# A change to a kernel

A Trainium2 kernel in raw Bass. Each change is traced through the code before it is run; then its result is given, and at the end why.

## The inputs

The reference program's inputs, by name, type and shape:

~~~text
x: float32 [100000, 32]
src: int32 [25000]
dst: int32 [25000]
edge_attr_10: float32 [25000, 10]
edge_attr_3: float32 [25000, 3]
edge_weight: float32 [25000]
L0_gnn_W1: float32 [10, 16]
L0_gnn_W2: float32 [16, 896]
L1_gnn_Wq: float32 [4, 32, 32]
L1_gnn_Wk: float32 [4, 32, 32]
L1_gnn_Wv: float32 [4, 32, 32]
L1_gnn_Wout: float32 [32, 32]
~~~

## The kernel

This version passes the check below. Parts that the changes do not touch are left out, as marked.

~~~python
import numpy as np
import concourse.bass as bass
from concourse import mybir
from contextlib import ExitStack
F32 = mybir.dt.float32
I32 = mybir.dt.int32
BF16 = mybir.dt.bfloat16
F16 = mybir.dt.float16
ALU = mybir.AluOpType
ACT = mybir.ActivationFunctionType
AX = mybir.AxisListType.X
P = 128
FEAT = 32
EMB = 10
HID = 16
MOUT = 8
# ... lines 17 to 19 left out
ROW_GAIN = 4096.0
# ... lines 21 to 23 left out
BIG = float(1 << 20)
FAR = 1.0e30
STEP_FAR = 200.0
def build_gnn(nc, x, src, dst, attr10, attr3, weight, W1, W2, Wq, Wk, Wv, Wout, out):
    N = x.shape[0]
    E = src.shape[0]
    GA = 7
    T = -(-E // P)
    T = -(-T // (4 * GA)) * (4 * GA)
    TAIL = E - (P - 1) * T
    NG = T // GA
    SC = 4 * MOUT
    VU = 2 * MOUT
    OG = 3 * MOUT
    OUTS = 2 * OG
# ... lines 39 to 48 left out
    FIRST = 3
# ... lines 50 to 53 left out
    DR = -(-RPP // NG)
    ND = NG
    DLAST = RPP - (ND - 1) * DR
    DREM = N - DP * RPP
    assert 0 < TAIL <= T and NG % 2 == 0 and GA % 2 == 1 and NCH % 2 == 1 and T % GA == 0 and 0 < DLAST < DR and DREM <= DP and HEADS == 4
    assert N <= 4 * 25600 and TURNS * GA == CH * NCH and TURNS * 2 == UNITS + 1
    HALF = T // 2
    CT = 14
    NCHUNK = T // CT
    PAIRS = CT // 2
    assert NCHUNK * CT == T and CT % 2 == 0 and HALF <= P and 2 * T <= 512
    NONE_ROW = P * T
# ... lines 66 to 85 stand in the diff
    F1 = FEAT + 1
    ctx = ExitStack()
    with ctx:
        def sb(name, shape, dt=F32):
            return ctx.enter_context(nc.sbuf_tensor(name, shape, dt))
        def pb(name, cols=512):
            return ctx.enter_context(nc.psum_tensor(name, [P, cols], F32))
        def sem(name):
            return ctx.enter_context(nc.semaphore(name))
        def part(area, at, *dims, parts=P):
            n = int(np.prod(dims))
            v = area[0:parts, at:at + n]
            names = "abcd"[:len(dims)]
            return v.rearrange(f"p ({' '.join(names)}) -> p {' '.join(names)}", **dict(zip(names, dims))) \
                if len(dims) > 1 else v
        idx_s = sb("src_index", [P, T], I32)
        idx_d = sb("dst_index", [P, T], I32)
        ridx = sb("sum_row_index", [P, T], I32)
        sidx = sb("scatter_index", [P, T], I32)
        fixidx = sb("fix_index", [P, 1], I32)
        rowidx = sb("first_row_index", [P, 1], I32)
# ... lines 107 to 113 left out
        edge_i = sb("edge_i", [P, 2], I32)
        edge_f = sb("edge_f", [P, 2])
        crossing = sb("crossing", [P, 3, FEAT])
        first_dst = sb("first_dst", [P, 1])
        row_base = sb("row_base", [P, 1], I32)
        row_basef = sb("row_basef", [P, 2])
        no_row_i = sb("zero_row_index", [P, 1], I32)
        no_row = sb("zero_row_index_f", [P, 2])
        xs = sb("x_rows", [P, T, 2, FEAT])
        run = sb("run", [P, T, FEAT])
        agg = sb("agg_or_stacks", [P, T * FEAT])
        h1d_area = sb("h1d_or_products", [P, T * FEAT])
        run_flat = run[:, :, :].rearrange("p t f -> p (t f)")
        aggr = part(agg, 0, T, FEAT)
        h1d = part(h1d_area, 0, T, FEAT)
        turned_area = sb("stack_turned", [P, 2 * HEADS * F1 * (GA + 1)])
        at = 0
        n = (GA * UNITS + 1) * SLOTS * VU // 2
        stack = part(agg, at, n).bitcast(F16)
# ... lines 133 to 135 left out
        assert n <= 2 * HEADS * F1 * (GA + 1)
        stackT = [part(agg, at, n, parts=KU).bitcast(F16).rearrange("c (u e) -> c u e", e=P),
                  part(turned_area, 0, n, parts=KU).bitcast(F16).rearrange("c (u e) -> c u e", e=P)]
        at += n
        cen = part(agg, at, NR, FEAT)
        at += NR * FEAT
        sqr = part(agg, at, NR, FEAT)
        at += NR * FEAT
        hrow = part(agg, at, GA, UNITS, VU)
# ... lines 145 to 150 stand in the diff
        prod = part(h1d_area, 0, 2 * GA, HID, OG)
        at = 2 * GA * HID * OG
# ... lines 153 to 156 left out
        assert at <= T * FEAT
# ... lines 158 to 162 left out
        hid = sb("hid", [P, 2, GA, HID])
# ... lines 164 to 167 left out
        at = 0
# ... lines 169 to 176 left out
        assert at <= 16 * T
        at = 0
# ... lines 179 to 207 left out
        at += 1
        end_rows = part(run_flat, at, 2, HEADS, FEAT)
# ... lines 210 to 217 stand in the diff
        dhi = sb("dst_steps_high", [P, T], F16)
        dlo = sb("dst_steps_low", [P, T], F16)
# ... lines 220 to 227 stand in the diff
        dsqr = sb("dsqr", [P, DR, FEAT])
        dstat = sb("dstat", [P, 4, DR])
# ... lines 230 to 241 left out
        w1bd = sb("w1bd", [GA * EMB, GA * HID])
        w_s = sb("w2_of_scalars", [KU, HID, OG], F16)
        w_v = sb("w2_of_vectors", [KU, HID, 2 * MOUT], F16)
# ... lines 245 to 247 left out
        stat_d = part(late, CT * P // 2, 4, T)
# ... lines 249 to 258 left out
        at = 0
        dst_i = part(run_flat, at, T).bitcast(I32)
        at += T
        dprev_i = part(run_flat, at, T).bitcast(I32)
# ... lines 263 to 265 left out
        dstep_i = part(run_flat, at, T).bitcast(I32)
        at += T
        dpart_i = part(run_flat, at, T).bitcast(I32)
# ... lines 269 to 289 left out
        assert at <= T * FEAT
        at = 0
        w2s = part(h1d_area, at, HID, OG, parts=SC)
        at += HID * OG
        w2d = part(h1d_area, at, HID, MOUT, parts=VU)
        at += HID * MOUT
        w2e = part(h1d_area, at, HID, MOUT, parts=VU)
        at += HID * MOUT
        w2v = part(h1d_area, at, HID, MOUT, parts=VU)
        at += HID * MOUT
        w2s_part = part(h1d_area, at, 2 * HID * OG // 2, parts=SC).bitcast(F16).rearrange(
            "p (a j o) -> p a j o", a=2, o=OG)
        at += 2 * HID * OG // 2
        w2v_part = part(h1d_area, at, 2 * HID * MOUT // 2, parts=VU).bitcast(F16).rearrange(
            "p (a j o) -> p a j o", a=2, o=MOUT)
        at += 2 * HID * MOUT // 2
        zero_row = part(h1d_area, at, FEAT)
        at += FEAT
        assert at <= 2 * GA * HID * OG
        small = pb("small")
        turn = [pb("turnA"), pb("turnB")]
        tens = [pb("tens0", 1024), pb("tens1", 1024)]
        sums = pb("sums")
# ... lines 313 to 318 stand in the diff
        dsum_p = part(small, at, DR, parts=DP)
        at += DR
        drec_p = part(small, at, DR, parts=DP)
        at += DR
        src_sum = part(small, at, GA)
# ... lines 324 to 330 stand in the diff
        out_rows = turn[1][:, 0:GA * FEAT]
        head_sum = turn[1][:, 2 * P:2 * P + HEADS * F1]
# ... lines 333 to 383 left out
        s_sumA = sem("first_tiles_summed")
# ... lines 385 to 393 left out
        s_embS = sem("emb_on_sbuf")
        s_hps = sem("hidden_product_ready")
        s_hid = sem("hidden_ready")
# ... lines 397 to 403 left out
        s_firsts = sem("first_run_sums_gathered")
# ... lines 405 to 409 left out
        s_fixd = sem("fix_rows_scattered")
        s_back = sem("running_sums_reloaded")
# ... lines 412 to 417 stand in the diff
        s_dc = sem("dst_centred")
        s_dq = sem("dst_squared")
# ... lines 420 to 455 left out
        def past(g, n):
            return g > n
        def fits(g):
            return g < NG
# ... lines 460 to 471 left out
        def _(sp):
            sp.wait_ge(s_pad, 1)
            edge_loads(sp, dst_i, dst, s_dst)
            edge_loads(sp, idx_s, src, s_src)
            sp.wait_ge(s_padf, 1)
# ... lines 477 to 480 left out
            sp.dma_start(edge_i[1:P, 0:1], border, allow_slow_non_contiguous=True).then_inc(s_borders, 16)
            border = dst[T:(P - 1) * T].rearrange("(p n) -> p n", n=T)[:, 0:1]
            sp.dma_start(edge_i[0:P - 2, 1:2], border, allow_slow_non_contiguous=True).then_inc(s_borders, 16)
# ... lines 484 to 490 left out
            def rows_of(d):
                return DLAST if d == ND - 1 else DR
            def slice_of(rows, d, n):
                return rows[:, d * (DR * FEAT):(d * DR + n) * FEAT]
            def load(d):
                n = rows_of(d)
                if d > 1:
                    sp.wait_ge(s_dout[d % 2], d // 2 * 16)
                sp.dma_start(xin[0:DP, d % 2, 0:n, :].rearrange("p r f -> p (r f)"), slice_of(xrows, d, n)
                             ).then_inc(s_xl[d % 2], 16)
                if n == DLAST:
                    sp.dma_start(xin[0:DREM, d % 2, DLAST, :], x[DP * RPP:N, :]).then_inc(s_xl[d % 2], 16)
            def store(d):
                n = rows_of(d)
                sp.wait_ge(s_ddone, d + 1)
                sp.dma_start(slice_of(orows, d, n), xin[0:DP, d % 2, 0:n, :].rearrange("p r f -> p (r f)")
                             ).then_inc(s_dout[d % 2], 16)
                if n == DLAST:
                    sp.dma_start(out[DP * RPP:N, :], xin[0:DREM, d % 2, DLAST, :]).then_inc(s_dout[d % 2], 16)
            def store_runs(i):
                a, b = MARKS[i] * GA, MARKS[i + 1] * GA
                sp.wait_ge(s_runc, MARKS[i + 1])
                sp.dma_start(rs_rows[:, a:b], run[:, a:b]).then_inc(s_rs, 16)
            load(0)
            load(1)
            sp.wait_ge(s_zero, 1)
            sp.dma_start(rs[NONE_ROW:NONE_ROW + P, :], zero_row).then_inc(s_zeroD, 16)
            sp.wait_ge(s_srcS, 1)
            for a in range(2):
                sp.dma_start(src_cols[a * HALF:(a + 1) * HALF, :], src_turned[:, a, :]).then_inc(s_srcD, 16)
            sp.wait_ge(s_srcD, 32)
            src_flat = src_cols.rearrange("(o t) e -> o (t e)", o=1)
            def spread_src(c):
                rows = src_flat[:, c * (CT * P):(c + 1) * (CT * P)]
                sp.dma_start(vb[:, :], rows.to_broadcast([P, CT * P])).then_inc(s_vb, 16)
            spread_src(0)
            sp.wait_ge(s_w2p, 1)
            for place, which in enumerate((0, 1, 0)):
                for u in range(2):
                    rows = slice((u * SLOTS + place) * VU, (u * SLOTS + place + 1) * VU)
                    sp.dma_start(w_s[rows, :, :], w2s_part[u * VU:(u + 1) * VU, which]).then_inc(s_w2, 16)
                    sp.dma_start(w_v[rows, :, u * MOUT:(u + 1) * MOUT], w2v_part[:, which]).then_inc(s_w2, 16)
            for g, d in SLICE1.items():
                store(d)
# ... lines 535 to 554 stand in the diff
                for d in slices_of(j):
                    store(d)
                    if d + 2 < ND:
                        load(d + 2)
            sp.wait_ge(s_dout[0], 16 * (ND // 2))
            sp.wait_ge(s_dout[1], 16 * (ND // 2 + 1))
        @block.gpsimd
        def _(pool):
# ... lines 563 to 570 left out
            def paced(t):
                if t == 10:
                    pool.wait_ge(s_gsb, 1)
                elif t == 11:
                    pool.wait_ge(s_w2p, 1)
                elif t == 12:
                    pool.wait_ge(s_cen, 1)
                elif t == 13:
                    pool.wait_ge(s_h, 1)
                elif t == 14:
                    pool.wait_ge(s_hi, 1)
                elif t == 15:
                    pool.wait_ge(s_lo, 1)
                elif 15 < t < 19:
                    pool.wait_ge(s_turned, t - 15)
                elif t == 19:
                    pool.wait_ge(s_tens, 1)
                elif t >= 20:
# ... lines 589 to 610 left out
            for t in range(T):
                c, i = t // CT, t % CT
                if i == 0:
                    pool.wait_ge(s_ridx, c + 1)
# ... lines 615 to 624 left out
            pool.wait_ge(s_dout[0], 16 * (ND // 2))
            pool.wait_ge(s_dout[1], 16 * (ND // 2 + 1))
# ... lines 627 to 635 left out
        def _(act):
# ... lines 637 to 662 left out
            nc.scalar.activation(gu[:, 1, :], sums[0:FEAT, P:2 * P], ACT.Copy,
                                 scale=1.0 / HEADS).then_inc(s_gsb, 1)
# ... lines 665 to 673 left out
            def deviation(n):
                act.wait_ge(s_var, n + 1)
                nc.scalar.activation(stat[:, 2, :], stat[:, 1, :], ACT.Sqrt, bias=eps_row[:, 0:1],
                                     scale=1.0 / (FEAT * ROW_GAIN ** 2)).then_inc(s_std, 1)
            def dense_square(d):
                act.wait_ge(s_dcen, d + 1)
                nc.scalar.activation(dsqr[0:DP], dcen[0:DP], ACT.Square).then_inc(s_dsq, 1)
            def dense_deviation(d):
                act.wait_ge(s_dvar, d + 1)
                nc.scalar.activation(dstat[0:DP, 2, :], dstat[0:DP, 1, :], ACT.Sqrt, bias=eps[0:DP, 0:1],
                                     scale=1.0 / FEAT).then_inc(s_dstd, 1)
            def stage_emb(n):
                nc.scalar.copy(embB[:], cols(emb, n)).then_inc(s_embB, 1)
            def take_emb(n):
                act.wait_ge(s_embT, n + 1)
                nc.scalar.copy(embT[:], small[0:GA * EMB, 0:P]).then_inc(s_embS, 1)
            def hidden(n, b):
                act.wait_ge(s_hps, n + 1)
                if past(n, 1):
                    act.wait_ge(s_tfree, (n - 1) * NDV)
                nc.scalar.activation(hid[:, b].rearrange("p t j -> p (t j)"), small[:, P:P + GA * HID], ACT.Relu,
                                     scale=hid_gain[:, 0:1]).then_inc(s_hid, 1)
# ... lines 696 to 703 left out
            def multiply(g, b, t):
                act.wait_ge(s_tens, g * GA + (t + 1))
                if past(g, 0):
                    if t < FIRST:
# ... lines 708 to 711 left out
                for j in range(HID):
                    last = nc.scalar.activation(prod[:, 2 * t:2 * t + 2, j, :], bank[:, :, j * OG:(j + 1) * OG],
                                                ACT.Copy, scale=hid[:, b, t, j:j + 1])
                last.then_inc(s_tact, 1)
            def flags(g, b):
                if past(g, 1):
                    act.wait_ge(s_run, g - 1)
                nc.scalar.copy(sameT[:, b, :, 1:], cols(same, g)[:, None, :].to_broadcast([P, FEAT, GA])
                               ).then_inc(s_same, 1)
# ... lines 721 to 726 stand in the diff
            act.wait_ge(s_flags, 1)
            stage_emb(0)
# ... lines 729 to 736 left out
            dense_square(0)
# ... lines 738 to 740 left out
            dense_deviation(0)
            def group(k, b):
                g = k * 2 + b
                next1, next2 = fits(g + 1), fits(g + 2)
# ... lines 745 to 750 left out
                    first_parts(g + 1)
                if next2:
# ... lines 753 to 758 stand in the diff
                    hidden(g + 1, 1 - b)
                    turned(g + 1, 1 - b, range(1))
# ... lines 761 to 766 stand in the diff
                    dense_deviation(SLICE1[g])
                if past(g, 0):
# ... lines 769 to 782 left out
            gates(NG - 1)
            keep_run(NG - 1, 1)
            def compare(c, pairs):
# ... lines 786 to 803 stand in the diff
                nc.scalar.activation(cols(h1d, j, BW), cols(h1d, j, BW), ACT.Relu).then_inc(s_dq, 1)
            def dst_deviation(j):
# ... lines 806 to 820 stand in the diff
                    act.wait_ge(s_bv, g - 1)
                nc.scalar.activation(q1s[:, b], c1s[:, b], ACT.Square)
                nc.scalar.activation(cols(aggr, g), c1s[:, b], ACT.Relu).then_inc(s_bq, 1)
            def src_deviation(g):
                act.wait_ge(s_bv, g + 1)
                nc.scalar.activation(cols(stat_d[:, 3, :], g), cols(stat_d[:, 3, :], g), ACT.Sqrt, bias=eps[:, 0:1],
                                     scale=1.0 / FEAT).then_inc(s_bd, 1)
            def take_turned(g, b):
                act.wait_ge(s_hdT, g + 1)
                if past(g, 1):
# ... lines 831 to 844 left out
            def first_segments(g, b):
                act.wait_ge(s_num, g + 1)
                for t in range(GA):
                    last = nc.scalar.activation(
                        head_rows[:, t, :], numer[:, b, :, 1 + t], ACT.Copy,
                        scale=last_of_first[:, g * GA + t:g * GA + t + 1])
                last.then_inc(s_hb, 1)
            def take_out(g):
                act.wait_ge(s_osum, g + 1)
                nc.scalar.copy(cols(aggr, g).rearrange("p t f -> p (t f)"), out_rows).then_inc(s_orow, 1)
                if fits(g + 1):
                    nc.scalar.copy(head_rows[:, GA, :], head_sum).then_inc(s_hkeep, 1)
            def group2(g, b):
                if fits(g + 1):
                    take_turned(g + 1, 1 - b)
                    segment_steps(g + 1, 1 - b)
                if past(g, 0):
# ... lines 862 to 878 left out
            first_segments(NG - 1, 1)
            take_out(NG - 1)
            act.wait_ge(s_sm, NG + 1)
            nc.scalar.activation(end_w, end_diff, ACT.Exp).then_inc(s_e, 1)
        @block.tensor
        def _(pe):
# ... lines 885 to 890 left out
            for a in range(3):
                mm = nc.tensor.transpose(small[0:FEAT, a * P:(a + 1) * P], crossing[:, a, :], ident[:])
# ... lines 893 to 905 left out
            nc.tensor.transpose(small[0:1, 3 * P:3 * P + SC], wmax[:, 0:1], ident[0:SC, 0:SC]).then_inc(s_wmaxT, 1)
            pe.wait_ge(s_wtop, 1)
            nc.tensor.matmul(small[:, 3 * P + SC:3 * P + SC + 1], ones_row[:], wtop[:], start=True, stop=True
# ... lines 909 to 914 left out
            def turn_emb(n):
# ... lines 916 to 927 stand in the diff
                for c in chunks:
                    if past(n, 0) or c > 1:
# ... lines 930 to 936 left out
            def product(g, b, t):
                pe.wait_ge(s_turned, g * NCH + ((TURNS * t + TURNS - 1) // CH + 1))
                if past(g, 0) or t > 1:
# ... lines 940 to 945 left out
                nc.tensor.matmul(bank[:, 0:HID * OG], stackT[b][:, TURNS * t, :], w_s[:].rearrange("c j o -> c (j o)"),
                                 start=True, stop=True)
                vec = bank[:, 512:512 + HID * OG].rearrange("p (j o) -> p j o", o=OG)
# ... lines 949 to 951 left out
            def sum_tiles(terms, n, a, b):
                for j in range(n):
                    mm = nc.tensor.matmul(sums[:, a * OUTS:b * OUTS].rearrange("p (c o) -> p c o", o=OG), ident[:],
                                          terms[:, :, j, :], start=(j == 0), stop=(j == n - 1))
                return mm
            def sum_rest(g):
                pe.wait_ge(s_tfree, (g + 1) * NDV)
                pe.wait_ge(s_tact, (g + 1) * NACT)
                if past(g, 0):
                    pe.wait_ge(s_tanh, g)
                    pe.wait_ge(s_vmix, g)
                sum_tiles(prod[:, 2 * FIRST:], HID, FIRST, GA).then_inc(s_sumB, 1)
# ... lines 964 to 969 stand in the diff
                product(g, b, 0)
# ... lines 971 to 973 left out
                product(g, b, 2)
# ... lines 975 to 980 stand in the diff
                if more:
# ... lines 982 to 987 stand in the diff
                if more:
# ... lines 989 to 999 left out
            sum_rest(NG - 1)
            sum_first(NG - 1)
# ... lines 1002 to 1011 stand in the diff
                        of = steps[:, tile * P:(tile + 1) * P]
                        nc.tensor.matmul(parts_at[i % 2][:, i // 2, j:j + 1], of, one_col[:], start=True, stop=True)
                        nc.tensor.matmul(bank[:, j * T:(j + 1) * T], of, dhi[:], start=True, stop=False)
                        mm = nc.tensor.matmul(bank[:, j * T:(j + 1) * T], of, dlo[:], start=False, stop=True)
                    mm.then_inc(s_diff, 1)
            def cross(n, done):
# ... lines 1018 to 1020 left out
                nc.tensor.transpose(small[0:n, 0:P], ends[:, 0, 0:n], ident[:])
                nc.tensor.transpose(small[0:n, P:2 * P], ends[:, 1, 0:n], ident[:]).then_inc(s_endT, 1)
                pe.wait_ge(s_carT, done + 1)
                nc.tensor.transpose(small[:, 2 * P:2 * P + n], carryT[0:n, 0, :], ident[0:n, 0:n])
                nc.tensor.transpose(small[:, 2 * P + FEAT:2 * P + FEAT + n], carryT[0:n, 1, :],
# ... lines 1026 to 1036 stand in the diff
                if past(g, 0):
                    pe.wait_ge(s_hdS, g)
                for side, rows in enumerate((cols(h1d, g), cols(aggr, g))):
# ... lines 1040 to 1049 left out
            def query(g, b):
                pe.wait_ge(s_hdS, g + 1)
                if past(g, 0):
                    pe.wait_ge(s_qfree, g)
                of_heads(tens[0], b, 0, gbd).then_inc(s_q, 1)
            def outputs(g, b):
                if past(g, 0):
# ... lines 1057 to 1063 left out
            def sum_heads(g):
                pe.wait_ge(s_hb, g + 1)
                if past(g, 0):
# ... lines 1067 to 1085 left out
            pe.wait_ge(s_hs, NBLK)
# ... lines 1087 to 1096 left out
        def _(dve):
# ... lines 1098 to 1115 left out
            v.tensor_scalar(idx_d[:], dstf[:], float(N - 1), None, ALU.min).then_inc(s_idx, 1)
# ... lines 1117 to 1250 left out
            def second_part(n):
                dve.wait_ge(s_hi, n + 1)
                v.tensor_tensor(slots[:, :, 2, :], hflat, slots[:, :, 0, :], ALU.subtract).then_inc(s_lo, 1)
            def halve(g):
                v.drain()
                if past(g, 0):
                    dve.wait_ge(s_sumA, g)
                dve.wait_ge(s_tact, g * NACT + 1)
                v.tensor_tensor(first_half, prod[:, 0:2 * FIRST, 0:HID // 2, :],
                                prod[:, 0:2 * FIRST, HID // 2:, :], ALU.add).then_inc(s_half, 1)
            def multiply(g, b, t):
                dve.wait_ge(s_tens, g * GA + (t + 1))
                if t == 0:
                    dve.wait_ge(s_hid, g + 1)
                v.tensor_tensor(
# ... lines 1266 to 1268 left out
                    hid[:, b, t, :][:, None, :, None].to_broadcast([P, 2, HID, OG]), ALU.mult).then_inc(s_tfree, 1)
# ... lines 1270 to 1273 left out
            def dense_centre(d, dsum=dstat[0:DP, 0, :]):
                v.scalar_tensor_tensor(dcen[0:DP], xin[0:DP, d % 2], float(FEAT),
                                       spread(dsum, 2, [DP, DR, FEAT]),
                                       ALU.mult, ALU.subtract).then_inc(s_dcen, 1)
# ... lines 1278 to 1306 left out
            v.tensor_scalar(dhi[:], dpart, 128.0, None, ALU.mult)
            v.scalar_tensor_tensor(dstep, dpart, -512.0, dstep, ALU.mult, ALU.add)
            v.drain()
            v.tensor_scalar(dlo[:], dstep, 0.25, None, ALU.mult)
# ... lines 1311 to 1322 left out
            def outputs(g, b):
                dve.wait_ge(s_sumB, g + 1)
                dve.wait_ge(s_sumA, g + 1)
                v.tensor_tensor(vmix[:], spread(outs[:, :, VU:OG], 3, [P, GA, MOUT, 3]),
# ... lines 1327 to 1329 left out
                v.tensor_tensor(vmix[:], vmix[:], outs[:, :, OG:].rearrange("p t (k w) -> p t w k", k=3), ALU.add
                                ).then_inc(s_vmix, 1)
            def messages(g, b):
# ... lines 1333 to 1340 left out
                if past(g, 1):
                    dve.wait_ge(s_runc, g - 1)
# ... lines 1343 to 1348 stand in the diff
                g = k * 2 + b
# ... lines 1350 to 1355 stand in the diff
                    row_sums(k + 1, b)
                if g - 1 in SLICE1:
                    dense_scale(SLICE1[g - 1])
                    dense_add(SLICE1[g - 1])
# ... lines 1360 to 1363 left out
                if g in SLICE1:
                    dense_sums(SLICE1[g])
                if past(g, 0):
# ... lines 1367 to 1370 left out
                if g in SLICE1:
                    v.drain()
                    dense_centre(SLICE1[g])
                if past(g, 0):
# ... lines 1375 to 1377 left out
                if past(g, 0):
# ... lines 1379 to 1383 left out
                if g in SLICE1:
                    dense_variance(SLICE1[g])
# ... lines 1386 to 1390 left out
                group(k, 1)
            group(NP - 1, 0)
# ... lines 1393 to 1415 stand in the diff
                                           ALU.subtract)
                v.drain()
                v.tensor_scalar(found_f[:, 1], found_f[:, 1], 0.00124, None, ALU.is_gt)
                v.drain()
                v.scalar_tensor_tensor(found_f[:, 0], found_f[:, 0], no_row[:, 1:2], found_f[:, 1], ALU.add, ALU.mult)
                v.drain()
                v.tensor_scalar(cols(ridx, c, CT), found_f[:, 0], no_row[:, 0:1], None, ALU.add).then_inc(s_ridx, 1)
# ... lines 1423 to 1428 stand in the diff
                dve.wait_ge(s_endT, done + 1)
                if far:
# ... lines 1431 to 1435 left out
                v.tensor_tensor(endT[0:n, 0, 1:P], f0[:, 1:P], small[0:n, 0:P - 1], op)
                v.tensor_tensor(endT[0:n, 1, 0:P - 1], f1[:, 0:P - 1], small[0:n, P + 1:2 * P], op)
# ... lines 1438 to 1444 left out
                v.tensor_copy(carry[:, :, 0:n], small[:, 2 * P:2 * P + 2 * FEAT].rearrange(
                    "p (a n) -> p a n", a=2)[:, :, 0:n])
                if far:
# ... lines 1448 to 1460 stand in the diff
            dense_variance(GAP[0])
            dense_scale(GAP[0], drec_p)
            dense_add(GAP[0])
            dense_sums(GAP[1], dsum_p)
            v.drain()
            dense_centre(GAP[1], dsum_p)
            dense_variance(GAP[1])
            dve.wait_ge(s_back, 16)
            v.tensor_tensor(run[:, :, :], run[:, :, :], spread(is_last_p, 2, [P, T, FEAT]), ALU.mult)
            v.drain()
            for f in range(FEAT):
# ... lines 1472 to 1481 stand in the diff
            def dst_centre(j):
                at = cols(x1d, j, BW)
                v.tensor_tensor(at, at, cols(run, j, BW), ALU.add)
                v.drain()
                v.tensor_reduce(dst_sum, at, AX, ALU.add)
                v.drain()
                v.scalar_tensor_tensor(cols(h1d, j, BW), at, float(FEAT),
                                       spread(dst_sum, 2, [P, BW, FEAT]),
                                       ALU.mult, ALU.subtract).then_inc(s_dc, 1)
            def dst_variance(j):
                dve.wait_ge(s_dq, j + 1)
                v.tensor_reduce(cols(stat_d[:, 2, :], j, BW), cols(run, j, BW), AX, ALU.add).then_inc(s_dv, 1)
            def dst_scale(j):
                dve.wait_ge(s_dd, j + 1)
                v.reciprocal(dst_rec, cols(stat_d[:, 2, :], j, BW))
# ... lines 1497 to 1528 stand in the diff
                v.tensor_tensor(cols(aggr, g), cols(aggr, g), cols(xs, g)[:, :, 0, :], ALU.add)
                v.drain()
                v.tensor_reduce(src_sum, cols(aggr, g), AX, ALU.add)
                v.drain()
                v.scalar_tensor_tensor(c1s[:, b], cols(aggr, g), float(FEAT),
                                       spread(src_sum, 2, [P, GA, FEAT]), ALU.mult,
                                       ALU.subtract).then_inc(s_bc, 1)
# ... lines 1536 to 1547 left out
            def accumulate(g, b):
                if past(g, 1):
# ... lines 1550 to 1556 left out
            def divide(g, b):
                if past(g, 0):
# ... lines 1559 to 1561 left out
            def group2(g, b):
# ... lines 1563 to 1565 left out
                if past(g, 0):
# ... lines 1567 to 1569 left out
                if past(g, 0):
# ... lines 1571 to 1575 left out
                if past(g, 0):
# ... lines 1577 to 1580 left out
                if past(g, 0):
# ... lines 1582 to 1587 left out
                if past(g, 0):
                    dve.wait_ge(s_e, g)
                v.tensor_tensor(below_max, score[:, :, 1:], max_run[:, b, :, 1:], ALU.subtract)
                v.tensor_tensor(max_step, max_run[:, b, :, 0:GA], max_run[:, b, :, 1:], ALU.subtract)
# ... lines 1592 to 1594 left out
                if fits(g + 1):
                    source_variance(g + 1, 1 - b)
                if past(g, 0):
                    divide(g - 1, 1 - b)
                if fits(g + 2):
                    source_rows(g + 2, b)
            dve.wait_ge(s_dv, NBLK)
# ... lines 1602 to 1604 left out
            v.memset(far_run, -FAR)
            v.memset(head_rows[:, GA, :], 0.0)
# ... lines 1607 to 1613 stand in the diff
                group2(2 * k + 1, 1)
            weigh(NG - 1, 1)
            v.drain()
            weighted(NG - 1, 1)
# ... lines 1618 to 1622 left out
            accumulate(NG - 1, 1)
# ... lines 1624 to 1629 left out
            divide(NG - 1, 1)
# ... lines 1631 to 1636 left out
            v.tensor_tensor(end_diff, ends[:, :, 0:HEADS], limit, ALU.subtract).then_inc(s_sm, 1)
            dve.wait_ge(s_orow, NG)
            v.tensor_copy(end_rows[:, 1], head_sum[:, 0:HF].rearrange("p (h f) -> p h f", h=HEADS))
            v.tensor_copy(end_rows[:, 0], numer[:, 1, 0:HF, GA].rearrange("p (h f) -> p h f", h=HEADS))
            dve.wait_ge(s_e, NG + 1)
# ... lines 1642 to 1678 left out
~~~

## The check

Each version is built for the chip and then run in the instruction-level simulator with its race detector on. The run must end, and the outputs must be finite and agree with the reference within bounds. A version can fail by a data race, a semaphore race, a deadlock, NaN or inf, wrong values, a read of memory that it has not written, or a refusal by the build. The simulator fills memory that was never written with NaN and refuses most reads of bytes that still belong to an earlier tile. The race detector takes semaphore waits and drains, with what follows from them, as order. Queue order serves between TensorE's matmuls and transposes, except in the row-tile case below; on another engine it does not order a compute instruction's write after an earlier compute instruction's read, whatever the distance. It also counts as data races, when nothing orders them, two engines on one PSUM bank and 32-partition quadrant, reads included; two matmuls from different row tiles of one tiling mode into one bank and quadrant; and two Pool instructions in which different Q7 cores both read or both write the same 16 partitions, the cores being counted from each operand's start partition. A wait on an engine's compute instruction covers its earlier compute instructions. Most reads of SBUF or PSUM bytes last written under another tensor's name are refused, padding included.

## Change 1, to the kernel above

~~~diff
--- before.py
+++ after.py
@@ -66,20 +66,22 @@
     rs = nc.dram_tensor("run_sums", [P * T + P, FEAT], F32, kind="Internal").ap()
     src_cols = nc.dram_tensor("src_by_columns", [T, P], F32, kind="Internal").ap()
     NP = NG // 2
-    SLICE1 = {g: d for d, g in enumerate(g for g in range(-1, NG) if g not in (2, 5, 8, 11, 14, 16, 17, 20, 22, 24, 25, 27))}
+    SLICE1 = {g: d for d, g in enumerate(g for g in range(-1, NG) if g not in (3, 7, 11, 15, 19, 23, 27))}
     GAP = (len(SLICE1), len(SLICE1) + 1)
     NB = 4
     BW = NB * GA
     NBLK = NG // NB
-    C1 = 5
+    S1 = NG // PAIRS
+    C1 = S1 + 5
     STEPS = NCHUNK - C1
     D2 = len(SLICE1) + 2
-    PER = -(-(ND - D2) // STEPS)
-    assert NBLK * NB == NG and NBLK < STEPS
+    assert NBLK * NB == NG and 0 < STEPS < NBLK and S1 * PAIRS == NG and ND - D2 <= NBLK
     def slices_of(j):
-        return range(D2 + j * PER, min(D2 + (j + 1) * PER, ND))
+        return range(D2 + j, min(D2 + j + 1, ND))
     MARKS = (0, 10, 18, NG - 2, NG)
     assert all(m in SLICE1 for m in MARKS[1:-1])
+    SPREADS = (1, 8, 16, 22)
+    assert all(g in SLICE1 and c * PAIRS <= g < (c + 1) * PAIRS for c, g in enumerate(SPREADS)) and len(SPREADS) == S1
     LEAD1 = 4
     AHEAD = 23
     HF = HEADS * FEAT
@@ -145,6 +147,8 @@
         at += NR * ROW
         vprod = part(agg, at, GA, VU, 3)
         at += NR * MOUT * 3
+        first_half = part(agg, at, 2 * FIRST, HID // 2, OG)
+        at += 2 * FIRST * (HID // 2) * OG
         assert at <= T * FEAT
         hflat = hrow.rearrange("p t u c -> p (t u) c")
         assert ROW * 2 == UNITS * VU
@@ -210,8 +214,7 @@
         at += 2 * HEADS * FEAT
         assert at <= T * FEAT
         numer = part(turned_area, 0, 2, HEADS * F1, GA + 1)
-        late = sb("halves_or_steps", [P, CT * P // 2 + 4 * T])
-        first_half = part(late, 0, 2 * FIRST, HID // 2, OG)
+        late = sb("steps_and_stats", [P, CT * P // 2 + 4 * T])
         vb = sb("src_everywhere", [P, CT * P])
         steps = part(late, 0, CT * P // 2).bitcast(F16)
         below = sb("below", [P, 4, T], BF16)
@@ -220,8 +223,8 @@
         one_col = sb("one_column", [P, 1], F16)
         bias_q = sb("bias_of_src", [P, T])
         greater = sb("counts_greater", [P, T])
-        found_i = sb("found_i", [P, CT], I32)
-        found_pad = sb("found_f", [P, 2, 16])
+        found_i = sb("found_i", [P, S1 * CT], I32)
+        found_pad = sb("found_f", [P, 2, S1 * CT])
         found_f = found_pad[:, :, 0:CT]
         xin = sb("xin", [P, 2, DR, FEAT])
         dcen = sb("dcen", [P, DR, FEAT])
@@ -313,6 +316,9 @@
         outs = sums[:, 0:GA * OUTS].rearrange("p (t o) -> p t o", o=OUTS)
         found_in = [sums, turn[1]]
         parts_at = [bank[:, 2 * T:2 * T + 8].rearrange("p (m j) -> p m j", j=2) for bank in found_in]
+        early_in = small[:, P + GA * HID:P + GA * HID + T]
+        early_parts = small[:, P + GA * HID + T:P + GA * HID + T + S1 * CT]
+        assert P + GA * HID + T + S1 * CT <= 512
         is_last_p = part(small, 0, T)
         holds_p = part(small, T, T)
         at = 2 * T
@@ -324,7 +330,7 @@
         at += GA
         dst_sum = part(small, at, BW)
         at += BW
-        assert at <= 512 and CT <= 16
+        assert at <= 512
         terms = tens[1][:, :].rearrange("p (n t) -> p n t", t=GA + 1)
         den_rec = part(small, 0, HEADS, GA)
         dst_rec = part(small, HEADS * GA, BW)
@@ -412,6 +418,8 @@
         s_rsg = [sem(f"sums_gathered{i}") for i in range(NG)]
         s_vb = sem("src_spread")
         s_S = sem("steps_ready")
+        s_diff1 = sem("early_differences_ready")
+        s_cnt1 = sem("early_counts_ready")
         s_diff = sem("differences_ready")
         s_cnt = sem("counts_ready")
         s_ridx = sem("sum_rows_found")
@@ -535,20 +543,24 @@
                 load(d + 2)
                 if g in MARKS[1:]:
                     store_runs(MARKS.index(g) - 1)
+                if g in SPREADS:
+                    c = SPREADS.index(g) + 1
+                    sp.wait_ge(s_S, c)
+                    spread_src(c)
             store_runs(len(MARKS) - 2)
-            for c in range(1, C1 + 1):
+            for c in range(S1 + 1, C1 + 1):
                 sp.wait_ge(s_S, c)
                 spread_src(c)
-                if c == 1:
+                if c == S1 + 1:
                     sp.wait_ge(s_fixd, 16)
                     sp.dma_start(run[:, :, :], rs_rows).then_inc(s_back, 16)
-                if c == 2:
+                if c == S1 + 2:
                     store(GAP[0])
-                if c == 3:
+                if c == S1 + 3:
                     load(GAP[0] + 2)
             store(GAP[1])
             load(GAP[1] + 2)
-            for j in range(STEPS):
+            for j in range(NBLK):
                 if C1 + j + 1 < NCHUNK:
                     sp.wait_ge(s_S, C1 + j + 1)
                     spread_src(C1 + j + 1)
@@ -721,6 +733,11 @@
             def gates(g):
                 act.wait_ge(s_vmix, g + 1)
                 nc.scalar.activation(gate[:, 0], outs[:, :, 0:VU], ACT.Tanh).then_inc(s_tanh, 1)
+            def count_early(g, j):
+                t = 2 * g + j
+                act.wait_ge(s_diff1, t + 1)
+                nc.scalar.activation(below[:, t % 4], early_in, ACT.Sigmoid, bias=bias_q[:, t:t + 1], scale=256.0,
+                                     accum_out=greater[:, t:t + 1]).then_inc(s_cnt1, 1)
             def keep_run(g, b):
                 act.wait_ge(s_run, g + 1)
                 nc.scalar.copy(cols(run, g), runT[:, b, :, 1:].rearrange("p f t -> p t f")).then_inc(s_runc, 1)
@@ -753,6 +770,7 @@
                     square(g + 2)
                 if g in SLICE1:
                     dense_square(SLICE1[g])
+                count_early(g, 0)
                 if past(g, 0):
                     gates(g - 1)
                 if next1:
@@ -761,6 +779,7 @@
                 multiply(g, b, BY_ACT[1])
                 if next1:
                     turned(g + 1, 1 - b, range(1, 2))
+                count_early(g, 1)
                 if next2:
                     deviation(g + 2)
                 if g in SLICE1:
@@ -786,18 +805,18 @@
                 of = cols(bias_q, c, CT)
                 to = cols(greater, c, CT)
                 for i in pairs:
-                    act.wait_ge(s_diff, c * PAIRS + (i + 1))
+                    act.wait_ge(s_diff, (c - S1) * PAIRS + (i + 1))
                     bank = found_in[i % 2]
                     for j in range(2):
                         t = 2 * i + j
                         last = nc.scalar.activation(below[:, t % 4], bank[:, j * T:(j + 1) * T], ACT.Sigmoid,
                                                     bias=of[:, t:t + 1], scale=256.0, accum_out=to[:, t:t + 1])
                     last.then_inc(s_cnt, 1)
-            for c in range(C1):
+            for c in range(S1, C1):
                 compare(c, range(PAIRS))
-                if c < len(GAP):
-                    dense_square(GAP[c])
-                    dense_deviation(GAP[c])
+                if c - S1 < len(GAP):
+                    dense_square(GAP[c - S1])
+                    dense_deviation(GAP[c - S1])
             def dst_square(j):
                 act.wait_ge(s_dc, j + 1)
                 nc.scalar.activation(cols(run, j, BW), cols(h1d, j, BW), ACT.Square)
@@ -806,15 +825,15 @@
                 act.wait_ge(s_dv, j + 1)
                 nc.scalar.activation(cols(stat_d[:, 2, :], j, BW), cols(stat_d[:, 2, :], j, BW), ACT.Sqrt,
                                      bias=eps[:, 0:1], scale=1.0 / FEAT).then_inc(s_dd, 1)
-            for j in range(STEPS):
-                for i, d in enumerate(slices_of(j)):
+            for j in range(NBLK):
+                for d in slices_of(j):
                     dense_square(d)
-                    if i == 0 and j < NBLK:
-                        dst_square(j)
+                dst_square(j)
+                for d in slices_of(j):
                     dense_deviation(d)
-                if j < NBLK:
-                    dst_deviation(j)
-                compare(C1 + j, range(PAIRS))
+                dst_deviation(j)
+                if j < STEPS:
+                    compare(C1 + j, range(PAIRS))
             def src_square(g, b):
                 act.wait_ge(s_bc, g + 1)
                 if past(g, 1):
@@ -916,12 +935,15 @@
                 pe.wait_ge(s_embB, n + 1)
                 if past(n, 0):
                     pe.wait_ge(s_embS, n)
+                if past(n, 1):
+                    pe.wait_ge(s_cnt1, 2 * (n - 1))
                 nc.tensor.transpose(small[0:GA * EMB, 0:P], embB[:].rearrange("p t c -> p (t c)"), ident[:]
                                     ).then_inc(s_embT, 1)
             def hidden_product(n):
                 pe.wait_ge(s_embS, n + 1)
                 if past(n, 0):
                     pe.wait_ge(s_hid, n)
+                    pe.wait_ge(s_cnt1, 2 * (n - 1) + 1)
                 nc.tensor.matmul(small[:, P:P + GA * HID], embT[:], w1bd[:], start=True, stop=True).then_inc(s_hps, 1)
             def turn_units(n, b, chunks):
                 pe.wait_ge(s_lo, n + 1)
@@ -964,6 +986,20 @@
             def sum_first(g):
                 pe.wait_ge(s_half, g + 1)
                 sum_tiles(first_half, HID // 2, 0, FIRST).then_inc(s_sumA, 1)
+            def search_early(g, j):
+                t = 2 * g + j
+                pe.wait_ge(s_S, g // PAIRS + 1)
+                if past(t, 0):
+                    pe.wait_ge(s_cnt1, t)
+                if fits(g + 1):
+                    if j == 0:
+                        pe.wait_ge(s_embS, g + 2)
+                    else:
+                        pe.wait_ge(s_hid, g + 2)
+                of = steps[:, t % CT * P:(t % CT + 1) * P]
+                nc.tensor.matmul(early_parts[:, t:t + 1], of, one_col[:], start=True, stop=True)
+                nc.tensor.matmul(early_in, of, dhi[:], start=True, stop=False)
+                nc.tensor.matmul(early_in, of, dlo[:], start=False, stop=True).then_inc(s_diff1, 1)
             def group(k, b):
                 g = k * 2 + b
                 more = fits(g + 1)
@@ -975,6 +1011,7 @@
                 if past(g, 0):
                     sum_rest(g - 1)
                 product(g, b, 3)
+                search_early(g, 0)
                 if past(g, 0):
                     sum_first(g - 1)
                 product(g, b, 4)
@@ -982,6 +1019,7 @@
                     hidden_product(g + 1)
                     turn_units(g + 1, 1 - b, range(1))
                 product(g, b, 5)
+                search_early(g, 1)
                 if more:
                     turn_units(g + 1, 1 - b, range(1, 2))
                 product(g, b, 6)
@@ -1002,10 +1040,10 @@
             def search(c, pairs):
                 pe.wait_ge(s_S, c + 1)
                 for i in pairs:
-                    if i == 0 and past(c, 0):
-                        pe.wait_ge(s_cnt, c * PAIRS)
-                    elif i > 1 or past(c, 0):
-                        pe.wait_ge(s_cnt, c * PAIRS + (i - 1))
+                    if i == 0 and past(c, S1):
+                        pe.wait_ge(s_cnt, (c - S1) * PAIRS)
+                    elif i > 1 or past(c, S1):
+                        pe.wait_ge(s_cnt, (c - S1) * PAIRS + (i - 1))
                     bank = found_in[i % 2]
                     for j in range(2):
                         tile = 2 * i + j
@@ -1026,11 +1064,9 @@
                                     ident[0:n, 0:n]).then_inc(s_car, 1)
             pe.wait_ge(s_tanh, NG)
             pe.wait_ge(s_vmix, NG)
-            search(0, range(PAIRS))
+            search(S1, range(PAIRS))
             cross(FEAT, 0)
-            for c in range(1, C1):
-                search(c, range(PAIRS))
-            for c in range(C1, NCHUNK):
+            for c in range(S1 + 1, NCHUNK):
                 search(c, range(PAIRS))
             def turn_rows(g):
                 pe.wait_ge(s_bq, g + 1)
@@ -1343,6 +1379,13 @@
                 v.tensor_tensor_scan(runT[:, b].rearrange("p f t -> p (f t)"),
                                      sameT[:, b].rearrange("p f t -> p (f t)"),
                                      msgT.rearrange("p f t -> p (f t)"), 0.0, ALU.mult, ALU.add).then_inc(s_run, 1)
+            def search_steps(c):
+                dve.wait_ge(s_vb, (c + 1) * 16)
+                if past(c, S1):
+                    dve.wait_ge(s_diff, (c - S1) * PAIRS)
+                elif past(c, 0):
+                    dve.wait_ge(s_diff1, c * CT)
+                v.tensor_scalar(steps[:], vb[:], first_dst[:, 0:1], None, ALU.is_ge).then_inc(s_S, 1)
             dve.wait_ge(s_w2, 16 * N_STACKS)
             dve.wait_ge(s_zeroD, 16)
             def group(k, b):
@@ -1350,6 +1393,8 @@
                 next1, next2 = fits(g + 1), fits(g + 2)
                 multiply(g, b, 0)
                 multiply(g, b, 1)
+                if g % PAIRS == 0:
+                    search_steps(g // PAIRS)
                 if next1:
                     normalize(g + 1)
                 if next2:
@@ -1393,23 +1438,32 @@
             group(NP - 1, 1)
             outputs(NG - 1, 1)
             messages(NG - 1, 1)
-            def search_steps(c):
-                dve.wait_ge(s_vb, (c + 1) * 16)
-                if past(c, 0):
-                    dve.wait_ge(s_diff, c * PAIRS)
-                else:
-                    dve.wait_ge(s_sumA, NG)
-                v.tensor_scalar(steps[:], vb[:], first_dst[:, 0:1], None, ALU.is_ge).then_inc(s_S, 1)
+            def decode_early():
+                dve.wait_ge(s_cnt1, S1 * CT)
+                above = greater[:, 0:S1 * CT]
+                v.tensor_copy(found_i[:], above)
+                v.drain()
+                v.tensor_copy(found_pad[:, 0], found_i[:])
+                v.drain()
+                v.tensor_tensor(found_pad[:, 1], above, found_pad[:, 0], ALU.subtract)
+                v.scalar_tensor_tensor(found_pad[:, 0], early_parts, float(T), found_pad[:, 0], ALU.mult, ALU.subtract)
+                v.drain()
+                v.tensor_scalar(found_pad[:, 1], found_pad[:, 1], 0.00124, None, ALU.is_gt)
+                v.drain()
+                v.scalar_tensor_tensor(found_pad[:, 0], found_pad[:, 0], no_row[:, 1:2], found_pad[:, 1], ALU.add,
+                                       ALU.mult)
+                v.drain()
+                v.tensor_scalar(ridx[:, 0:S1 * CT], found_pad[:, 0], no_row[:, 0:1], None, ALU.add).then_inc(s_ridx, S1)
             def decode(c):
-                dve.wait_ge(s_cnt, (c + 1) * PAIRS)
+                dve.wait_ge(s_cnt, (c - S1 + 1) * PAIRS)
                 above = cols(greater, c, CT)
-                by_pair = found_pad[:, 0, :].rearrange("p (m i j) -> p m i j", i=2, j=2)
-                v.tensor_copy(found_i[:], above)
-                v.drain()
-                v.tensor_copy(found_f[:, 0], found_i[:])
+                v.tensor_copy(found_i[:, 0:CT], above)
+                v.drain()
+                v.tensor_copy(found_f[:, 0], found_i[:, 0:CT])
                 v.drain()
                 v.tensor_tensor(found_f[:, 1], above, found_f[:, 0], ALU.subtract)
                 v.drain()
+                by_pair = found_pad[:, 0, 0:16].rearrange("p (m i j) -> p m i j", i=2, j=2)
                 for i in range(2):
                     at = by_pair[:, 0:(PAIRS + 1 - i) // 2, i, :]
                     v.scalar_tensor_tensor(at, parts_at[i][:, 0:(PAIRS + 1 - i) // 2, :], float(T), at, ALU.mult,
@@ -1423,6 +1477,7 @@
             def cross(n, done, far):
                 v.drain().then_inc(s_ends, 1)
                 if done == 0:
+                    decode_early()
                     dense_sums(GAP[0])
                     v.drain()
                     dense_centre(GAP[0])
@@ -1448,13 +1503,13 @@
                     v.memset(endT[0:n, 0, 0:1], 0.0)
                     v.memset(endT[0:n, 1, P - 1:P], 0.0)
                 v.drain()
-            search_steps(0)
+            search_steps(S1)
             v.drain()
             v.tensor_copy(ends[:, 0, :], runT[:, (NG - 1) % 2, :, GA])
             cross(FEAT, 0, False)
             v.tensor_tensor(fixrow[:], ends[:, 1, :], carry[:, 0, :], ALU.add).then_inc(s_fix, 1)
-            decode(0)
-            search_steps(1)
+            decode(S1)
+            search_steps(S1 + 1)
             v.tensor_copy(is_last_p, is_last[:])
             v.tensor_copy(holds_p, holds[:])
             v.tensor_scalar(same_far[:], same[:], FAR, -FAR, ALU.mult, ALU.add)
@@ -1472,10 +1527,10 @@
                 v.tensor_tensor_scan(run[:, ::-1, f], holds_p[:, ::-1], run[:, ::-1, f], carry[:, 1, f:f + 1],
                                      ALU.mult, ALU.add)
                 if f in (0, 10, 20):
-                    decode(1 + f // 10)
-                    search_steps(2 + f // 10)
-            v.drain()
-            assert C1 == 5
+                    decode(S1 + 1 + f // 10)
+                    search_steps(S1 + 2 + f // 10)
+            v.drain()
+            assert C1 == S1 + 5
             x1d = xs[:, :, 1, :]
             dense_scale(GAP[1], drec_p)
             dense_add(GAP[1])
@@ -1497,32 +1552,28 @@
                 v.drain()
                 v.tensor_tensor(cols(h1d, j, BW), cols(h1d, j, BW), spread(dst_rec, 2, [P, BW, FEAT]), ALU.mult
                                 ).then_inc(s_hs, 1)
-            decode(4)
+            decode(C1 - 1)
             v.tensor_tensor(last_of_first[:], is_last[:], first_run[:], ALU.mult)
             v.tensor_scalar(step_far[:], same[:, 0:T], STEP_FAR, -STEP_FAR, ALU.mult, ALU.add)
-            for j in range(STEPS):
-                for i, d in enumerate(slices_of(j)):
+            for j in range(NBLK):
+                for d in slices_of(j):
                     dense_sums(d, dsum_p)
                     v.drain()
                     dense_centre(d, dsum_p)
-                    if i == 0 and j < NBLK:
-                        dst_centre(j)
-                    if i == len(slices_of(j)) - 1 and 0 < j <= NBLK:
-                        dst_scale(j - 1)
-                    if i == 0:
-                        if j > 0:
-                            decode(C1 + j - 1)
-                        search_steps(C1 + j)
+                dst_centre(j)
+                if j > 0:
+                    dst_scale(j - 1)
+                if j > 0 and j <= STEPS:
+                    decode(C1 + j - 1)
+                if j < STEPS:
+                    search_steps(C1 + j)
+                for d in slices_of(j):
                     dense_variance(d)
-                    if i == len(slices_of(j)) - 1 and j < NBLK:
-                        dst_variance(j)
+                dst_variance(j)
+                for d in slices_of(j):
                     dense_scale(d, drec_p)
                     dense_add(d)
-                if len(slices_of(j)) == 0:
-                    decode(C1 + j - 1)
-                    search_steps(C1 + j)
-                    if j == NBLK:
-                        dst_scale(j - 1)
+            dst_scale(NBLK - 1)
             src_scale = stat_d[:, 3, :]
             def source_rows(g, b):
                 dve.wait_ge(s_rsg[g], 16 * GA)
@@ -1607,7 +1658,6 @@
             v.drain().then_inc(s_yinit, 1)
             source_rows(0, 0)
             source_rows(1, 1)
-            decode(NCHUNK - 1)
             source_variance(0, 0)
             for k in range(NP):
                 group2(2 * k, 0)
~~~

### Trace

1. The hunks, in order.
- Constants: new `SLICE1`, `S1`, `C1`, `SPREADS`, one slice per step.
- `first_half` moves from `late` into `agg`.
- `found_i` and `found_pad` widen to `S1 * CT`.
- `early_in` and `early_parts` are new views in PSUM bank `small`.
- An assert shrinks; `s_diff1` and `s_cnt1` are new.
- SP: `spread_src` 1 to 4 move into the slice loop; later chunks shift by `S1`.
- ACT: `count_early` runs twice a group; `s_diff` counts shift; the late loop runs `NBLK` trips.
- PE: `s_cnt1` waits in `turn_emb` and `hidden_product`; new `search_early`; `search` starts at `S1`.
- DVE: `search_steps` enters the groups; `decode_early` enters `cross`; the late loop is rewritten; the last `decode` moves.

2. Numbers. `E` is 25000, so `E / P` rounds up to 196, already a multiple of 28, which gives T = 196 and NG = 28. Then NCHUNK = 14, PAIRS = 7, S1 = 4, C1 = 9, STEPS = 5, NBLK = 7. `SLICE1` holds 29 − 7 = 22 entries, GAP = (22, 23), D2 = 24, and ND − D2 = 4 ≤ 7. MARKS 10, 18, 26 are in `SLICE1`. SPREADS 1, 8, 16, 22 are in it too and lie in 0–6, 7–13, 14–20, 21–27. Those asserts hold.

3. Space. `early_in` is columns 240–435 of `small` and `early_parts` is 436–491, so 492 ≤ 512. `first_half` adds 6·8·24 = 1152 floats to `agg`'s 6272; the other terms of that sum use left-out constants. `halve` writes it under `agg`'s name before `sum_first`, which waits on `s_half`.

4. Can PE and ACT meet on `small` inside a group?
- `search_early(g, 0)` waits `s_cnt1 >= 2g` and `s_embS >= g + 2`, so the previous count and `take_emb(g + 1)` are done.
- `hidden_product(g + 1)` waits `s_cnt1 >= 2g + 1`, which is `count_early(g, 0)`.
- `search_early(g, 1)` waits `s_hid >= g + 2`, which is `hidden(g + 1)`.
- `turn_emb(n)` waits `s_cnt1 >= 2(n − 1)`.
- For g = 0, `hidden(0)` is covered through DVE: `multiply(0, b, 0)` waits `s_hid >= 1`, then `search_steps(0)` raises `s_S`, which PE waits on.
- For g = 13, t = 26 and 27 use `steps` tiles 12 and 13 of chunk 1 and wait `s_S >= 2`.
- For g = 27, `hidden(27)` was waited on in `search_early(26, 1)`.

The calls of `turn_emb` and `take_emb` are left out. The printed waits alternate the two engines.

5. Written-bits. The `early_parts` matmul is a one-matmul group. The `early_in` pair, `start=True` then `start=False`, follows with nothing between. The Trainium skill, "PSUM — Partial Sum Buffer", states that a first matmul clears bits and not data, so earlier `early_parts` columns survive until they are decoded.

6. `vb` and `steps`. `search_steps(c)` runs in groups 0, 7, 14, 21 and waits `s_vb >= 16(c + 1)` and `s_diff1 >= 14c`, which is every matmul reading the previous chunk. SP issues spread c after `s_S >= c`, at g = 1, 8, 16, 22, each ahead of the group that needs it, with one DMA in flight on `s_vb`. `search_steps(4)` takes the `elif` and waits `s_diff1 >= 56`, the full count. Spreads 5–9 and then 10–13 complete the fourteen. The writers of `first_dst`, `bias_q` and `one_col` are left out.

7. Is there a cycle? `count_early(g, 0)` follows `dense_square`, which needs DVE's `dense_centre`, and PE holds products 5 and 6 behind that count. The places of DVE's later `multiply` calls are left out. `count_early(g, 1)` follows `turned(g + 1, ..., range(1, 2))`, whose `turn_units` follows `search_early(g, 1)` on PE, a forward chain. The printed lines form no cycle.

8. `decode_early`, neighbour by neighbour. These two lines stand back to back:
`v.tensor_tensor(found_pad[:, 1], above, found_pad[:, 0], ALU.subtract)`
`v.scalar_tensor_tensor(found_pad[:, 0], early_parts, float(T), found_pad[:, 0], ALU.mult, ALU.subtract)`
The first reads `found_pad[:, 0]`, 56 columns, and the second writes the same bytes. Does anything order them? No drain and no wait lies between. `decode` keeps a `v.drain()` at exactly this place. The check states that queue order off TensorE does not order a write after an earlier read. This is an unordered write-after-read in SBUF, present on every schedule that reaches it.

9. The same `scalar_tensor_tensor` reads `small`, columns 436–491, on all 128 partitions. It sits in DVE's `cross` after `v.drain().then_inc(s_ends, 1)` and before `dve.wait_ge(s_endT, done + 1)`. That is the window in which PE's `cross` writes `small[0:32, 0:P]` and `small[0:32, P:2 * P]`, in quadrant 0 of the same bank.
- The read does not follow the transposes: its only wait is `s_cnt1 >= 56`.
- PE's `search(4)` ahead of the transposes waits on `s_S >= 5`, raised before the read, and on `s_cnt` up to 5, from ACT's `compare`, which waits on PE alone.
- The three opening lines of PE's `cross` are left out and unchanged. A wait there on `s_ridx` would have hung the passing version, where `decode(0)` came after `cross`.
- `dense_sums(GAP[0])` in this window is called without `dsum_p`, unlike the later calls.

The PSUM page cited above states that different columns of one bank and quadrant still collide. This is a second likely data race, with those three lines unseen.

10. ACT's last read of `small` against those transposes: `count_early(27, 1)` precedes `gates(NG - 1)`, and PE waits `s_tanh >= NG`, which covers it.

11. `s_ridx`. `decode_early` adds 4 at once and decodes 4–13 add ten, making 14 for Pool's waits `c + 1`. Waits 1 to 4 are all met by the single increment. Whether the builder takes a compute increment of 4 is not shown by the code. `s_ridx` now rises before `fixrow`; the other waits of Pool's gathers are left out.

12. The late loop. `decode(8)` precedes it. `search_steps` 9–13 run at j = 0–4 and `decode` 9–13 at j = 1–5, each decode before the next `search_steps`. `decode(13)` waits `s_cnt >= 70`, ten chunks of seven. Slices 24–27 fall on j = 0–3 on SP, ACT and DVE alike. `dst_scale` runs for 0–5 inside and 6 after, seven increments for `s_hs >= NBLK`. `by_pair` takes 16 of 56 columns. The counts agree.

13. Operands. The new `scalar_tensor_tensor` has one PSUM tensor input, the Sigmoid reads PSUM from ACT, and the matmuls write fp32 within one bank. All are legal.

14. Weighing. The visible asserts hold and the group phase is ordered on the printed lines; a hang or refusal could come only from unseen lines. The first fault shown is in `decode_early`: the write over `found_pad[:, 0]` with no drain after its read, certain on every schedule. The bank conflict on `small` with PE's transposes falls at the same instruction. The forecast is a data race.

Verdict before the run: it fails with a data race (chance of passing: 4 in 100).

### Result

The version failed with a data race.

~~~text
PsumBankConflict: PSUM bank conflict (core 0): PE WRITE(small) and the earlier DVE READ(small) both use PSUM bank 0, partitions 0-31, and nothing orders them: the earlier instruction is DVE instruction #883 and engine PE is only synchronized with DVE instructions through #879.
Prior Instruction I-12227 : DVE TensorScalarPtr out=[dt.float32@found_f_set:[[112, 128], [1, 56]]] in=[dt.float32@small_set+436:[[512, 128], [1, 56]], 196, dt.float32@found_f_set:[[112, 128], [1, 56]]] op0=AluOpType.mult reverse0=False op1=AluOpType.subtract reverse1=False apply_transpose=False is_tensor_scalar_addr=False is_scalar_tensor_tensor=True is_tensor_tensor_scan=False negate_second_output=False 
Current Instruction I-9024 :  PE Matmult wait:S[first_run_sums_gathered]>=16 out=[dt.float32@small_set:[[512, 32], [1, 128]]] in=[dt.float32@ident_set:[[128, 128], [1, 128]], dt.float32@ends_set:[[64, 128], [1, 32]]] start_tensor_calc=True stop_tensor_calc=True is_transpose=True tile_size=(128, 32) tile_position=(0, 0) 
~~~

## Trying a fix

Step 9 found this fault. Instruction #883, reading 56 columns from `small_set+436`, is its `early_parts` read; the PE write is the first `cross` transpose, synchronized only through #879. The read must precede the `s_ends` increment. Step 8's missing drain needs mending too.

~~~diff
--- before.py
+++ after.py
@@ -1447,4 +1447,5 @@
                 v.drain()
                 v.tensor_tensor(found_pad[:, 1], above, found_pad[:, 0], ALU.subtract)
+                v.drain()
                 v.scalar_tensor_tensor(found_pad[:, 0], early_parts, float(T), found_pad[:, 0], ALU.mult, ALU.subtract)
                 v.drain()
@@ -1478,5 +1479,4 @@
                 v.drain().then_inc(s_ends, 1)
                 if done == 0:
-                    decode_early()
                     dense_sums(GAP[0])
                     v.drain()
@@ -1507,4 +1507,5 @@
             v.drain()
             v.tensor_copy(ends[:, 0, :], runT[:, (NG - 1) % 2, :, GA])
+            decode_early()
             cross(FEAT, 0, False)
             v.tensor_tensor(fixrow[:], ends[:, 1, :], carry[:, 0, :], ALU.add).then_inc(s_fix, 1)
~~~

The drain that raises `s_ends` now follows the read of `early_parts`, and PE likely waits on it before its transposes. The added drain orders the write over `found_pad[:, 0]`. No cycle appears: `s_cnt1 >= 56` needs only the finished group phase. `s_ridx` keeps its total of 14 but rises earlier, so a Pool gather could meet a reused area behind unseen waits. That risk is smaller than the likelihood of passing. Chance of passing: 76 in 100.

The patched version passed the check.

The patched version passed in the simulator and was not run on a chip. The patch cures the conflict and keeps the early search. It gives up an overlap: all of `decode_early`, not just its read, now precedes the `s_ends` increment. That the read "must precede" it is too strong: a PE wait on `s_ridx` before the transposes would order them too. That PE waits on `s_ends` is a guess at left-out lines: the message shows the transpose waiting on `first_run_sums_gathered`, and the opening lines of PE's `cross` are not printed. The added drain, which the cause says "needs mending", was not tested alone.

## Why change 1 failed

Two engines must not use one PSUM bank and quadrant unordered, even at disjoint columns: the rule is in the message and in the Trainium skill, "PSUM — Partial Sum Buffer". By that page a chip is harmed too if the accesses overlap, with status 1004 and wrong reads (not run). Before the change, the printed DVE code between the `s_ends` increment and the `s_endT` wait stayed off `small`.

The trace in hindsight. The outcome was right, but ranked on the wrong cause. Step 14's "The first fault shown is in `decode_early`: the write over `found_pad[:, 0]`" is false: the fault reported is the bank conflict, and that very write stands as the prior instruction with no report on `found_pad`. Step 8's claim that the pair is a race on every schedule is not borne out. The failing run got past that write without a report, and `dst_square` in the passing kernel has the same shape on ScalarE: a `Square` reading `cols(h1d, j, BW)`, then with no drain an in-place `Relu` over it. A version with the bank conflict cured and that pair left without a drain was not run. Step 9 named the real pair, window and quadrant, but called it only likely because PE's waits are left out; the message settles that they do not cover the read. The patched version settles, for the simulator, the doubts that rested on left-out lines or the builder: `agg` space (step 3), the alternation and cycle (steps 4, 7) and the increment of 4 (step 11).

To carry over. When a change adds a view in a PSUM bank that is already in use, place each access to it, read or write, against the semaphore that hands the bank to another engine. An access issued after that increment and before the answering wait is unordered against that engine's accesses to the same bank and quadrant, whatever its columns, unless another wait orders it.
